# A change to a kernel

A Trainium2 kernel in raw Bass. Each change is traced through the code before it is run; then its result is given, and at the end why.

## The inputs

From the reference program:

~~~python
kernel_name = 'mk_pixart_resid_d2_seqx_r4_68aa6a'
~~~

The reference program's inputs, by name, type and shape:

~~~text
x: float32 [16, 256, 256]
cond_1024: float32 [16, 256]
ctx_1024: float32 [16, 256, 256]
L0_xcond_W: float32 [256, 256]
L0_xcond_U: float32 [256, 256]
L0_ffn_Win: float32 [256, 64]
L0_ffn_bin_: float32 [64]
L0_ffn_W1: float32 [64, 16]
L0_ffn_b1: float32 [64, 16]
L0_ffn_W2: float32 [64, 16]
L0_ffn_b2: float32 [64]
L0_ffn_Wout: float32 [64, 256]
L0_ffn_bout: float32 [256]
L1_xcond_attn1_wq: float32 [256, 1024]
L1_xcond_attn1_wk: float32 [256, 1024]
L1_xcond_attn1_wv: float32 [256, 1024]
L1_xcond_attn1_wo: float32 [1024, 256]
L1_xcond_attn1_bo: float32 [256]
L1_xcond_attn2_wq: float32 [256, 1024]
L1_xcond_attn2_wk: float32 [256, 1024]
L1_xcond_attn2_wv: float32 [256, 1024]
L1_xcond_attn2_wo: float32 [1024, 256]
L1_xcond_attn2_bo: float32 [256]
L1_xcond_ff_w1: float32 [256, 2048]
L1_xcond_ff_b1: float32 [2048]
L1_xcond_ff_w2: float32 [1024, 256]
L1_xcond_ff_b2: float32 [256]
L1_xcond_norm1_w: float32 [256, 512]
L1_xcond_norm1_b: float32 [512]
L1_xcond_norm2_w: float32 [256, 512]
L1_xcond_norm2_b: float32 [512]
L1_xcond_norm3_w: float32 [256, 512]
L1_xcond_norm3_b: float32 [512]
L1_ffn_router_w: float32 [8, 256]
L1_ffn_wg: float32 [8, 256, 1024]
L1_ffn_wu: float32 [8, 256, 1024]
L1_ffn_wd: float32 [8, 1024, 256]
~~~

## The kernel

This version passes the check below. Parts that the changes do not touch are left out, as marked.

~~~python
from contextlib import ExitStack, contextmanager
import concourse.bass as bass
from concourse import mybir
ALU = mybir.AluOpType
ACT = mybir.ActivationFunctionType
AX = mybir.AxisListType
# ... lines 7 to 12 stand in the diff
        self.base, self.n = start, 0
        engine_tallies.append(self)
    def next(self, more=1):
        self.n += more
        return self.base + self.n
    def now(self):
        return self.base + self.n
@contextmanager
def repeat(eng, times, tallies, per):
    before = [(t, t.base, t.n) for t in tallies]
    with eng.Fori(0, times) as i:
        for t, base, n in before:
# ... lines 25 to 27 left out
        for t, base, n in before:
            assert t.n == per.get(t, 0), (t.n, per.get(t, 0), tallies.index(t))
    for t, base, n in before:
        t.base, t.n = base, n + times * per.get(t, 0)
def build(nc, x_in, cond_in, ctx_in, L0W, L0U, Win, bin_, W1, b1, W2, b2, Wout, bout,
          wq1, wk1, wv1, wo1, bo1, wq2, wk2, wv2, wo2, bo2, ffw1, ffb1, ffw2, ffb2,
          n1w, n1b, n2w, n2b, n3w, n3b, router_w, wg, wu, wd, out):
    B, S, D = x_in.shape
    DK = D // P
    BT = S // P
    GB = 2
    G = B // GB
    GT = GB * BT
    GS = GB * S
    NT = B * BT
    M = Win.shape[1]
    INNER = W1.shape[1]
    DI = wq1.shape[1]
    DH = 64
# ... lines 47 to 49 left out
    E = router_w.shape[0]
    NFE = wg.shape[2] // P
    CAP = int(1.25 * B * S / E)
    ET = CAP // P
    EH = CAP // 2
    SLOTS = E * CAP
    BLOCKS = SLOTS // P
    EPS = 1e-5
    assert GS == 512 and 2 * M == P and CAP % P == 0 and EH <= 512 and E % 2 == 0
    fac2_dram = nc.dram_tensor("cond_rows", [B, D], F32).ap()
    x3n_dram = nc.dram_tensor("x3_normed_rows", [B * S, D], F32).ap()
    CUTS = 2 * HP + NF
    NR = 3
    two = range(2)
    cut_tiles = nc.dram_tensor("cut_tiles", [CUTS, P, 4 * DK * P], F32).ap()
    with ExitStack() as ctx:
        def sb(name, shape, dt=F32):
            return ctx.enter_context(nc.sbuf_tensor(name, shape, dt))
        def sem(name):
            return ctx.enter_context(nc.semaphore(name))
        bank = [ctx.enter_context(nc.psum_tensor(f"bank{i}", [P, 512], F32)) for i in range(8)]
        attn = sb("attn", [P, NT * D])
        parts = sb("parts", [P, 30208], F32R)
        F_SIZE = 6144
        arena = sb("arena", [P, F_SIZE])
        xgs = [sb("xg", [P, GT, D]), sb("xg2", [P, GT, D])]
# ... lines 76 to 81 left out
        ident = sb("ident", [P, P])
        ones = sb("ones", [P, P])
        upper = sb("upper", [P, P])
# ... lines 85 to 101 left out
        warm = sb("warm", [P, 2 * G])
# ... lines 103 to 109 left out
        slot_token = sb("slot_token", [P, BLOCKS], U32)
        slot_weight = sb("slot_weight", [P, BLOCKS])
        def carve(tensor, sizes):
            at, views = 0, []
            for n in sizes:
                views.append(tensor[:, at:at + n])
                at += n
            assert at <= tensor.shape[1], at
            return views
# ... lines 119 to 131 left out
        def as_f32(ap):
            return ap.bitcast(F32)
# ... lines 134 to 276 left out
            def _(act):
                mine = []
                tr, fac, sd = Tally(mine), Tally(mine), Tally(mine)
                def turned():
                    act.wait_ge(tr_done, tr.next(2))
                    act.activation(nT[:, 1, :], bank[1][:, :], ACT.Copy).then_inc(hT_act, 1)
                def scores(g, more):
                    for j in range(2):
                        act.wait_ge(fac_done, fac.next())
                        act.activation(th[:, 2 * j:2 * j + 2, :], bank[2 + j][:, :], ACT.Tanh).then_inc(tanh_ready, 1)
                    if more:
                        turned()
                    for b in range(GB):
                        act.wait_ge(s_done, sd.next())
                        act.activation(attn[:, bass.ds((GT * g + b * DK) * D, DK * D)], bank[4 + b][:, :], ACT.Copy)
                turned()
                with repeat(act, G - 1, mine, {tr: 2, fac: 2, sd: 2}) as g:
                    scores(g, True)
                scores(G - 1, False)
# ... lines 296 to 378 left out
        raw_in = [sem(f"raw_in{i}") for i in range(4)]
        raw_hi = sem("raw_hi")
        raw_lo = sem("raw_lo")
# ... lines 382 to 386 left out
        raw = [t[:, :, :].rearrange("p t d -> p (t d)") for t in (xg, z, hat, ctx_nat)]
        pieces = []
# ... lines 389 to 397 left out
            def _(sp):
                for n, w in enumerate((n1w, n2w, n3w)):
                    sp.dma_start(normw[n], kd(w)).then_inc(normw_loaded, 16)
                for j, (src, _, _) in enumerate(pieces):
                    if j >= 4:
                        sp.wait_ge(raw_lo, j - 3)
                    dst = raw[j % 4] if len(src.shape) == 2 else raw[j % 4].rearrange("p (h n) -> p h n", h=4)
                    sp.dma_start(dst, src).then_inc(raw_in[j % 4], 16)
            @block.gpsimd
            def _(pool):
                for j, (_, hi, lo) in enumerate(pieces):
                    pool.wait_ge(raw_hi, j + 1)
                    pool.tensor_tensor(lo, raw[j % 4], as_f32(hi), ALU.subtract).then_inc(raw_lo, 1)
            @block.tensor
            def _(pe):
                pe.wait_ge(normw_loaded, 16 * 3)
                for n in range(3):
                    for c in range(2 * DK):
                        for k in range(DK):
                            o = (n * 2 * DK + c) * B
                            last = pe.matmul(bank[6][:, o:o + B], normw[n][:, k, c * P:(c + 1) * P], condT[:, k, :],
                                             start=(k == 0), stop=(k == DK - 1))
                last.then_inc(emb_done, 1)
            @block.vector
            def _(dve):
                for k in range(DK):
                    dve.tensor_reduce(colmax[:, k, :], by_dtile[:, k].rearrange("p b e -> p e b"), AX.X,
                                      ALU.max).then_inc(max_ready, 1)
                for k in range(DK):
                    dve.wait_ge(max_ready, k + 1)
                    dve.tensor_tensor(by_dtile[:, k], by_dtile[:, k],
                                      colmax[:, k, :].unsqueeze(1).to_broadcast([P, B, D]),
                                      ALU.subtract).then_inc(shifted, 1)
                for k in range(DK):
                    dve.wait_ge(exps_ready, k + 1)
                    dve.tensor_reduce(colsum[:, k, :], by_dtile[:, k].rearrange("p b e -> p e b"), AX.X,
                                      ALU.add).then_inc(dve_own, 1)
                    dve.wait_ge(dve_own, G * (GT + 2) + 2 * k + 1)
                    dve.reciprocal(colrec[:, k, :], colsum[:, k, :]).then_inc(dve_own, 1)
                    dve.wait_ge(dve_own, G * (GT + 2) + 2 * k + 2)
                    dve.tensor_tensor(by_dtile[:, k], by_dtile[:, k],
                                      colrec[:, k, :].unsqueeze(1).to_broadcast([P, B, D]),
                                      ALU.mult)
                dve.wait_ge(emb_done, 1)
                dve.wait_ge(setup_small, 16 * SMALL)
                for n in range(3):
                    for c in range(2 * DK):
                        o = (n * 2 * DK + c) * B
                        dve.tensor_scalar(emb[:, n, c, :], bank[6][:, o:o + B], norm_b[:, n, c:c + 1],
                                          1.0 if c < DK else 0.0, ALU.add, ALU.add)
# ... lines 448 to 549 left out
        RINGS = 4
# ... lines 551 to 558 left out
        def flat(t):
            return t[:, :, :].rearrange("p t d -> p (t d)")
# ... lines 561 to 565 left out
            return s <= 5 or 8 <= s <= 12 or s >= 15 and s != SL - 2
        def qk_bank(s):
# ... lines 568 to 573 stand in the diff
                def load_tile(n):
                    g, r = divmod(n, PER)
# ... lines 576 to 582 left out
                    sp.dma_start(as_f32(tile_flat[n % NR]), cut_tiles[i]).then_inc(tile_loaded[n % NR], 16)
# ... lines 584 to 620 left out
            def _(pool):
                mine = []
# ... lines 623 to 643 left out
                def x2_power():
                    for l in two:
                        part = slice(2 * BT * l, 2 * BT * (l + 1))
                        pool.wait_ge(varB_ready, var.next())
                        pool.tensor_tensor(x2_rstd[:, part], x2_var[:, part], minus_half[:, :], ALU.pow).then_inc(x2_scaled, 1)
                def slots(g):
# ... lines 650 to 661 left out
                    for q in range(2, 4):
# ... lines 663 to 665 left out
                        zl, xl = z[:, BT * l:BT * (l + 1), :], xgs[g % 2][:, BT * l:BT * (l + 1), :]
                        add_bias(xl, xl, FFB2).then_inc(pool_own, 1)
                        pool.wait_ge(pool_own, 2 * g + l + 1)
                        pool.tensor_tensor(zl, zl, xl, ALU.add).then_inc(x_taken, 1)
# ... lines 670 to 673 left out
                ctx_lo(0)
                x2_power()
# ... lines 676 to 681 stand in the diff
                    act.wait_ge(ctx_turned, DK * g + k + 1)
                    act.activation(ctxT[:, k, :], bank[6][:, :], ACT.Copy).then_inc(ctx_saved, 1)
                def hi_ctx(g):
                    for k in range(DK):
                        act.wait_ge(ctx_saved, DK * g + k + 1)
                        act.activation(ctx_p[0][:, k, :], ctxT[:, k, :], ACT.Copy).then_inc(ctx_hi, 1)
                def turned_x1(g, l):
                    act.wait_ge(x1_turned, 2 * g + l + 1)
                    act.activation(nTB[:, :, l * S:(l + 1) * S], bank[7][:, :].rearrange("p (k n) -> p k n", k=DK),
                                   ACT.Copy).then_inc(x1T_saved, 1)
# ... lines 692 to 724 left out
                def exps(g, s, u):
                    N = SL * g + s
# ... lines 727 to 815 left out
                for g in range(G):
# ... lines 817 to 819 left out
                    if g < G - 1:
# ... lines 821 to 826 stand in the diff
            def _(pe):
                def turn_tiles(src, k, b):
# ... lines 829 to 837 left out
                def l0_out(g, l):
# ... lines 839 to 842 left out
                    for t in range(BT):
                        for k in range(DK):
                            at = ((GB * g + l) * DK + k) * D
# ... lines 846 to 905 left out
                def proj_v(m, t, b, o):
                    q, pairs = divmod(m, HP // 2)
                    a, at = q // 2, lane_of(q) * S + t * P
# ... lines 909 to 914 left out
                def scores(g, s):
                    N = SL * g + s
                    for t in range(BT):
                        for n, (i, j) in enumerate(PASSES):
                            for u in two:
                                rows = slice(u * DH, (u + 1) * DH)
# ... lines 921 to 954 left out
                def slot(g, s):
                    N = SL * g + s
# ... lines 957 to 1092 left out
            def _(dve):
# ... lines 1094 to 1176 left out
                def slot(g, s):
                    N = SL * g + s
# ... lines 1179 to 1407 left out
                g = G - 1
                add_x3(g, 1)
# ... lines 1410 to 1500 stand in the diff
                for j in range(TURNED):
                    last = pe.transpose(bank[4][:, j * P:(j + 1) * P],
                                        wm.rearrange("p t e -> p (t e)")[:, j * P:(j + 1) * P], ident[:, :])
# ... lines 1504 to 1529 stand in the diff
                def link(ins):
# ... lines 1531 to 1541 stand in the diff
                dve.wait_ge(exp_lg, 1)
                link(dve.tensor_reduce(lsum, ex, AX.X, ALU.add))
# ... lines 1544 to 1559 left out
                dve.tensor_tensor(tmp, oh1, over_e(top_w[:, 0, :]), ALU.mult)
                link(dve.tensor_tensor(tmp2, oh2, over_e(top_w[:, 1, :]), ALU.mult))
# ... lines 1562 to 1598 stand in the diff
                link(dve.tensor_tensor(ge, wm, over_t(thr[:, :]), ALU.is_gt))
# ... lines 1600 to 1640 stand in the diff
                    dve.tensor_reduce(by_c(place)[:, c, :], tmp2, AX.X, ALU.add)
                    link(dve.tensor_tensor(cand, onehot, keep, ALU.mult))
                    link(dve.tensor_reduce(by_token[:, c, :], cand, AX.X, ALU.add))
                link(dve.scalar_tensor_tensor(place, kept, -float(SLOTS), place, ALU.mult, ALU.add))
                link(dve.tensor_scalar(place, place, float(SLOTS), None, ALU.add))
                link(dve.tensor_scalar(block_of, place, 1.0 / P, -(P / 2 - 0.5) / P, ALU.mult, ALU.add))
# ... lines 1647 to 1673 stand in the diff
        gu_cut = sem("gu_cut")
        down_hi = sem("down_hi")
        down_cut = sem("down_cut")
# ... lines 1677 to 1684 left out
        down_done = sem("down_done")
        eo_saved = [sem(f"eo_saved{t}") for t in range(ET)]
        eo_added = sem("eo_added")
        raw_gu, raw_down, x_e = carve(attn, [4 * PIECE, 2 * PIECE, ET * D])
        x_e = x_e.rearrange("p (t d) -> p t d", t=ET)
# ... lines 1690 to 1699 left out
        with nc.Block() as block:
            @block.sync
            def _(sp):
                sources = (wg.rearrange("e (k p) n -> p (e k) n", p=P), wu.rearrange("e (k p) n -> p (e k) n", p=P),
                           wd.rearrange("e (f p) n -> p (e f) n", p=P))
                def load_gu(e):
                    for n in range(2):
                        sp.dma_start(raw_gu[:, n * 2 * PIECE:(n + 1) * 2 * PIECE].rearrange("p (k n) -> p k n", k=DK),
                                     sources[n][:, e * DK:(e + 1) * DK, :]).then_inc(gu_loaded, 16)
# ... lines 1709 to 1720 stand in the diff
                def gather(e):
# ... lines 1722 to 1733 stand in the diff
                def cut_next(e):
                    for j in (1, 3):
                        pool.wait_ge(gu_hi, 4 * e + j + 1)
                        pool.tensor_tensor(piece(gu_p[1], j), piece(raw_gu, j), as_f32(piece(gu_p[0], j)),
                                           ALU.subtract).then_inc(gu_cut, 1)
# ... lines 1739 to 1750 stand in the diff
                    cut_next(e)
                    scatter(e)
                scatter(E - 1)
                pool.wait_ge(eo_added, 16 * ET * E)
            @block.scalar
            def _(act):
                mine = []
# ... lines 1758 to 1762 left out
                def expert(e, more):
# ... lines 1764 to 1777 left out
                    for t in (1, 3):
                        act.wait_ge(down_done, dn.next(2))
                        act.activation(eo_tile[t], bank[DOWN[t]][:, 0:D], ACT.Copy,
                                       scale=slot_weight[:, e * ET + t:e * ET + t + 1]).then_inc(eo_saved[t], 1)
# ... lines 1782 to 1785 left out
            @block.tensor
            def _(pe):
# ... lines 1788 to 1802 stand in the diff
                            pe.wait_ge(eo_saved[t], e)
                    for u in range(UPS):
# ... lines 1805 to 1813 left out
                                                     start=(k == 0 and m == 0), stop=(k == DK - 1 and m == 2))
                        last.then_inc(up_done, 1)
# ... lines 1816 to 1823 stand in the diff
                            for m, (i, j) in enumerate(PASSES):
# ... lines 1825 to 1828 left out
                        last.then_inc(down_done, 1)
# ... lines 1830 to 1835 left out
            def _(dve):
                mine = []
# ... lines 1838 to 1843 left out
                def expert(e, more):
# ... lines 1845 to 1853 left out
                    if more:
                        for j in (0, 2):
                            dve.wait_ge(gu_hi, gh.next(1 if j == 0 else 2))
                            dve.tensor_tensor(piece(gu_p[1], j), piece(raw_gu, j), as_f32(piece(gu_p[0], j)),
                                              ALU.subtract).then_inc(gu_cut, 1)
                        gh.next()
                        lo_xT()
                    if e:
                        dve.wait_ge(eo_added, 16 * ET * e)
                    for t in (0, 2, 4):
                        dve.wait_ge(down_done, dn.next(2 if t else 1))
# ... lines 1865 to 1870 stand in the diff
_INS = ['x', 'cond_1024', 'ctx_1024', 'L0_xcond_W', 'L0_xcond_U', 'L0_ffn_Win', 'L0_ffn_bin_', 'L0_ffn_W1',
# ... lines 1872 to 1891 left out
~~~

## The check

Each version is built for the chip and then run in the instruction-level simulator with its race detector on. The run must end, and the outputs must be finite and agree with the reference within bounds. A version can fail by a data race, a semaphore race, a deadlock, NaN or inf, wrong values, a read of memory that it has not written, or a refusal by the build. The simulator fills memory that was never written with NaN and refuses most reads of bytes that still belong to an earlier tile.

## Change 1, to the kernel above

~~~diff
--- before.py
+++ after.py
@@ -7,6 +7,7 @@
 F32 = mybir.dt.float32
 F32R = mybir.dt.float32r
 U32 = mybir.dt.uint32
+BF16 = mybir.dt.bfloat16
 P = 128
 class Tally:
     def __init__(self, engine_tallies, start=0):
@@ -568,6 +569,105 @@
             return bank[2] if s == 1 else bank[4]
         def up_bank(u):
             return (u - 1) % 4 if u else 4
+        r_own = sem("r_own")
+        shifted_lg = sem("shifted_lg")
+        exp_lg = sem("exp_lg")
+        masks_ready = sem("masks_ready")
+        counted = sem("counted")
+        part_ready = sem("part_ready")
+        iota_set = sem("iota_set")
+        pre_done = sem("pre_done")
+        place_ready = sem("place_ready")
+        inverted = sem("inverted")
+        slots_ready = sem("slots_ready")
+        expert_cut = carve(parts, [2 * DK * NFE * P] * 2 + [NFE * D] * 2 + [DK * CAP] * 2 + [NFE * CAP] * 2)
+        gu_p, down_p, xT_p, act_p = (expert_cut[2 * i:2 * i + 2] for i in range(4))
+        first_cut = sem("first_cut")
+        PIECE = 1024
+        first = [(w[0, k * P:(k + 1) * P, :], *(part[:, (n * DK + k) * PIECE:(n * DK + k + 1) * PIECE] for part in gu_p))
+                 for n, w in enumerate((wg, wu)) for k in range(DK)]
+        (prob, eqm, cand, oh1, oh2, wm, memb, ge, keep, first_t, by_e, run, turned, iota_e, slot_e, tmp, tmp2, iota100,
+         ex, less_t) = [c.rearrange("p (t e) -> p t e", t=NT) for c in carve(arena, [NT * E] * 20)]
+        INT = mybir.dt.int32
+        xg2 = flat(xgs[1])
+        expert_i = xg2[:, 0:NT * E].bitcast(INT).rearrange("p (t e) -> p t e", t=NT)
+        token_i = xg2[:, 256:256 + NT].bitcast(INT)
+        token_f = xg2[:, 288:288 + NT]
+        top_p, top_w = (xg2[:, 320 + 64 * i:384 + 64 * i].rearrange("p (c t) -> p c t", c=2) for i in two)
+        by_token = xg2[:, 448:448 + 4 * NT].rearrange("p (c t) -> p c t", c=4)
+        thr, part, room = (xg2[:, 576 + E * i:576 + E * (i + 1)] for i in range(3))
+        thr_q, flag_q, passed, *_ = (xg2[:, 600 + i:601 + i] for i in range(8))
+        trial, chosen, counted_here, base, *held = (xg2[:, 4 * i:4 * i + 4] for i in range(6))
+        powers = [xg2[:, 32 + 4 * i:36 + 4 * i] for i in range(3)]
+        quarters = xg2[:, 48:51]
+        iota_i = xg2[:, 640:640 + P].bitcast(INT)
+        iota_row = xg2[:, 768:768 + P]
+        place, block_of = (xg2[:, 896 + 64 * i:960 + 64 * i] for i in two)
+        by_c = lambda v: v.rearrange("p (c t) -> p c t", c=2)
+        SPARE_T = (CAP + P) // P
+        spare = xg2[:, 608:608 + E]
+        spare_rank = tmp[:, 0:SPARE_T, :]
+        PLACED = 2 * NT
+        SPARES = E * SPARE_T
+        BATCH = 8
+        RING_A = 5
+        at_row = [act_p[0][:, r * BATCH * P:(r + 1) * BATCH * P].rearrange("p (n m) -> p n m", n=BATCH) for r in range(RING_A)]
+        spare_row = [attn[:, NT * 2 * BLOCKS + k * E * P // 2:NT * 2 * BLOCKS + (k + 1) * E * P // 2].bitcast(BF16).rearrange(
+            "p (e m) -> p e m", e=E) for k in range(SPARE_T)]
+        spare_part = xg2[:, 616:616 + SPARE_T].bitcast(BF16).rearrange("p (k w) -> p k w", w=2)
+        at_block = attn[:, 0:PLACED * 2 * BLOCKS].rearrange("p (n w b) -> p n w b", n=PLACED, w=2)
+        hot = attn[:, 5632:5632 + NT * BLOCKS].rearrange("p (n b) -> p n b", n=NT)
+        by_slot = attn[:, 7168:7168 + BLOCKS]
+        less = less_t.rearrange("p t e -> p (t e)")[:, 0:P]
+        TURNED = NT * E // P
+        assert P % E == 0 and NT * E % P == 0
+        wm_turned, ge_turned, scratch = (c.rearrange("p t e -> p (t e)") for c in (cand, by_e, turned))
+        same_expert, pick = scratch[:, 0:P], scratch[:, P:P + E]
+        consts_set = sem("consts_set")
+        wm_ready = sem("wm_ready")
+        wm_turned_ready = sem("wm_turned_ready")
+        part_q_ready = sem("part_q_ready")
+        counted_q = sem("counted_q")
+        thr_found = sem("thr_found")
+        thr_turned = sem("thr_turned")
+        def in_order(v):
+            return v.rearrange("p t e -> p (t e)").rearrange("p (e t) -> p t e", e=E)
+        def over_e(v):
+            return v.unsqueeze(2).to_broadcast([P, NT, E])
+        def over_t(v):
+            return v.unsqueeze(1).to_broadcast([P, NT, E])
+        TINY = 2.0 ** -126
+        ROUND = 1.5 * 2.0 ** 23
+        LEAPS = (32, 8, 2)
+        QUARTERINGS = 11
+        COUNTS = len(LEAPS) + 1 + QUARTERINGS + 1
+        def routing_iotas(pool):
+            pool.iota(expert_i[:, :, :], [[0, NT], [1, E]], base=0, channel_multiplier=0).then_inc(iota_set, 1)
+            pool.iota(token_i[:, :], [[P, NT]], base=0, channel_multiplier=1).then_inc(iota_set, 1)
+            pool.iota(iota_i, [[1, P]], base=0, channel_multiplier=0).then_inc(iota_set, 1)
+        def routing_constants(dve):
+            dve.wait_ge(iota_set, 3)
+            dve.tensor_copy(iota_row, iota_i)
+            dve.tensor_copy(token_f[:, :], token_i[:, :])
+            dve.tensor_copy(iota_e, expert_i[:, :, :]).then_inc(consts_set, 1)
+            dve.wait_ge(consts_set, 1)
+            dve.tensor_scalar(iota100, iota_e, 100.0, None, ALU.add)
+            dve.tensor_tensor(less, upper[:, :], ones[:, :], ALU.subtract)
+            dve.memset(first_t, 1.0).then_inc(consts_set, 1)
+            dve.tensor_reduce(pick, ident[:, :].rearrange("p (a b) -> p b a", b=E), AX.X, ALU.add).then_inc(consts_set, 1)
+            dve.wait_ge(consts_set, 3)
+            dve.memset(first_t.rearrange("p t e -> p (t e)").rearrange("p (e t) -> p e t", e=E)[:, :, 0:1], 0.0)
+            dve.tensor_copy(same_expert.rearrange("p (a b) -> p a b", b=E), pick.unsqueeze(1).to_broadcast([P, P // E, E]))
+            for i, leap in enumerate(LEAPS[1:] + (1,)):
+                for j in range(4):
+                    dve.memset(powers[i][:, j:j + 1], 2.0 ** (leap * j))
+            for j in range(4):
+                dve.memset(trial[:, j:j + 1], TINY * 2.0 ** (LEAPS[0] * j))
+            for j in range(3):
+                dve.memset(quarters[:, j:j + 1], 0.25 * (j + 1))
+            for k in range(SPARE_T):
+                dve.memset(spare_part[:, k, 0:1], float(k))
+                dve.tensor_copy(spare_part[:, k, 1:2], token_f[:, 0:1])
         with nc.Block() as block:
             @block.sync
             def _(sp):
@@ -676,6 +776,7 @@
                 for g in range(G):
                     slots(g)
                 power(every)
+                routing_iotas(pool)
             @block.scalar
             def _(act):
                 def turned_ctx(g, k):
@@ -821,6 +922,7 @@
                         act.activation(warm[:, 2 * g + 1:2 * g + 2], ones[:, 0:1], ACT.Exp)
                         begin(g + 1)
                     else:
+                        act.activation(warm[:, 2 * g + 1:2 * g + 2], ones[:, 0:1], ACT.Exp)
                         turned_x3(g, 0, 2)
                         turned_x3(g, 1, 3)
             @block.tensor
@@ -1410,91 +1512,20 @@
                 added().then_inc(x3_ready, 1)
                 stats_of(range(GT), of(z))
                 apply_to(range(GT), of(z), of(ctx_nat), x3_normed)
+                routing_constants(dve)
                 save_logits(g, 3)
-        r_own = sem("r_own")
-        shifted_lg = sem("shifted_lg")
-        exp_lg = sem("exp_lg")
-        masks_ready = sem("masks_ready")
-        counted = sem("counted")
-        part_ready = sem("part_ready")
-        iota_set = sem("iota_set")
-        pre_done = sem("pre_done")
-        place_ready = sem("place_ready")
-        inverted = sem("inverted")
-        slots_ready = sem("slots_ready")
-        expert_cut = carve(parts, [2 * DK * NFE * P] * 2 + [NFE * D] * 2 + [DK * CAP] * 2 + [NFE * CAP] * 2)
-        gu_p, down_p, xT_p, act_p = (expert_cut[2 * i:2 * i + 2] for i in range(4))
-        PIECE = 1024
-        first = [(w[0, k * P:(k + 1) * P, :], *(part[:, (n * DK + k) * PIECE:(n * DK + k + 1) * PIECE] for part in gu_p))
-                 for n, w in enumerate((wg, wu)) for k in range(DK)]
-        first += [(wd[0, j * 512:(j + 1) * 512, :].rearrange("(h p) n -> p h n", p=P),
-                   *(part[:, j * PIECE:(j + 1) * PIECE] for part in down_p)) for j in range(2)]
-        (prob, eqm, cand, oh1, oh2, wm, memb, ge, keep, tot, run_a, run_b, rank, iota_e, slot_e, tmp, tmp2, iota100,
-         ex, above) = [c.rearrange("p (t e) -> p t e", t=NT) for c in carve(arena, [NT * E] * 20)]
-        INT = mybir.dt.int32
-        xg2 = flat(xgs[1])
-        expert_i = xg2[:, 0:NT * E].bitcast(INT).rearrange("p (t e) -> p t e", t=NT)
-        token_i = xg2[:, 256:256 + NT].bitcast(INT)
-        token_f = xg2[:, 288:288 + NT]
-        top_p, top_w = (xg2[:, 320 + 64 * i:384 + 64 * i].rearrange("p (c t) -> p c t", c=2) for i in two)
-        by_token = xg2[:, 448:448 + 4 * NT].rearrange("p (c t) -> p c t", c=4)
-        thr, part, room = (xg2[:, 576 + E * i:576 + E * (i + 1)] for i in range(3))
-        thr_q, sel_q, trial_q, below_q, part_q, flag_q, *step_q = (xg2[:, 600 + i:601 + i] for i in range(8))
-        iota_i = xg2[:, 640:640 + P].bitcast(INT)
-        iota_row = xg2[:, 768:768 + P]
-        place, block_of = (xg2[:, 896 + 64 * i:960 + 64 * i] for i in two)
-        by_c = lambda v: v.rearrange("p (c t) -> p c t", c=2)
-        SPARE_T = (CAP + P) // P
-        spare = xg2[:, 608:608 + E]
-        spare_rank = tmp[:, 0:SPARE_T, :]
-        PLACED = 2 * NT
-        SPARES = E * SPARE_T
-        RING_A = 8
-        at_row = [arena[:, 5120 + r * P:5120 + (r + 1) * P] for r in range(RING_A)]
-        at_block = attn[:, 0:PLACED * 3 * BLOCKS].rearrange("p (n w b) -> p n w b", n=PLACED, w=3)
-        by_slot = attn[:, PLACED * 3 * BLOCKS:PLACED * 3 * BLOCKS + BLOCKS]
-        TURNED = NT * E // P
-        assert P % E == 0 and NT * E % P == 0
-        wm_turned, ge_turned, scratch = (c.rearrange("p t e -> p (t e)") for c in (cand, run_a, rank))
-        same_expert, pick = scratch[:, 0:P], scratch[:, P:P + E]
-        wm_ready = sem("wm_ready")
-        wm_turned_ready = sem("wm_turned_ready")
-        part_q_ready = sem("part_q_ready")
-        counted_q = sem("counted_q")
-        thr_found = sem("thr_found")
-        thr_turned = sem("thr_turned")
-        def over_e(v):
-            return v.unsqueeze(2).to_broadcast([P, NT, E])
-        def over_t(v):
-            return v.unsqueeze(1).to_broadcast([P, NT, E])
-        HALVINGS = 23
-        DOUBLINGS = (64, 32, 16, 8, 4, 2, 1)
-        TINY = 2.0 ** -126
-        ROUND = 1.5 * 2.0 ** 23
-        COUNTS = 1 + len(DOUBLINGS) + HALVINGS
         with nc.Block() as block:
-            @block.gpsimd
-            def _(pool):
-                pool.iota(expert_i[:, :, :], [[0, NT], [1, E]], base=0, channel_multiplier=0).then_inc(iota_set, 1)
-                pool.iota(token_i[:, :], [[P, NT]], base=0, channel_multiplier=1).then_inc(iota_set, 1)
-                pool.iota(iota_i, [[1, P]], base=0, channel_multiplier=0).then_inc(iota_set, 1)
-                for j, (_, hi, lo) in enumerate(first):
-                    pool.wait_ge(raw_hi, len(pieces) + j + 1)
-                    pool.tensor_tensor(lo, raw[j % 4], as_f32(hi), ALU.subtract).then_inc(raw_lo, 1)
             @block.sync
             def _(sp):
                 for j, (src, _, _) in enumerate(first):
-                    if j >= 4:
-                        sp.wait_ge(raw_lo, len(pieces) + j - 3)
-                    dst = raw[j % 4] if len(src.shape) == 2 else raw[j % 4].rearrange("p (h n) -> p h n", h=4)
-                    sp.dma_start(dst, src).then_inc(raw_in[j % 4], 16)
+                    sp.dma_start(raw[j], src).then_inc(raw_in[j], 16)
             @block.scalar
             def _(act):
                 act.wait_ge(shifted_lg, 1)
                 act.activation(ex, tmp, ACT.Exp).then_inc(exp_lg, 1)
                 for j, (_, hi, _) in enumerate(first):
-                    act.wait_ge(raw_in[j % 4], 16 * (len(pieces[j % 4::4]) + j // 4 + 1))
-                    act.activation(hi, raw[j % 4], ACT.Copy).then_inc(raw_hi, 1)
+                    act.wait_ge(raw_in[j], 16 * (len(pieces[j::4]) + 1))
+                    act.activation(hi, raw[j], ACT.Copy).then_inc(raw_hi, 1)
             @block.tensor
             def _(pe):
                 pe.wait_ge(wm_ready, 1)
@@ -1504,26 +1535,29 @@
                 last.then_inc(wm_turned_ready, 1)
                 for n in range(COUNTS):
                     pe.wait_ge(part_q_ready, n + 1)
-                    pe.matmul(bank[n % 2][:, 0:1], same_expert, part_q[:, :], start=True, stop=True).then_inc(counted_q, 1)
+                    pe.matmul(bank[n % 2][:, 0:4], same_expert, counted_here, start=True, stop=True).then_inc(counted_q, 1)
                 pe.wait_ge(thr_found, 1)
                 pe.transpose(bank[5][:, 0:P], thr_q[:, 0:1].to_broadcast([P, P]), ident[:, :]).then_inc(thr_turned, 1)
                 pe.wait_ge(part_ready, 1)
                 pe.matmul(bank[6][:, 0:E], ones[:, :], part[:, :], start=True, stop=True).then_inc(counted, 1)
                 for n, mask in enumerate((eqm, keep)):
-                    pe.wait_ge(masks_ready, n + 1)
-                    src = mask.rearrange("p t e -> p (t e)")
-                    pe.matmul(bank[2][:, 0:NT * E], upper[:, :], src, start=True, stop=True)
-                    pe.matmul(bank[3][:, 0:NT * E], ones[:, :], src, start=True, stop=True).then_inc(pre_done, 1)
-                for n in range(SPARES):
-                    e, k = divmod(n, SPARE_T)
-                    pe.wait_ge(place_ready, n + 1)
-                    pe.matmul(bank[6][:, e:e + 1], at_row[n % RING_A], token_f[:, k:k + 1], start=(n == 0),
-                              stop=(n == SPARES - 1), skip_group_check=True).then_inc(inverted, 1)
-                for n in range(PLACED):
-                    at = SPARES + n
-                    pe.wait_ge(place_ready, at + 1)
-                    pe.matmul(bank[7][:, 0:3 * BLOCKS], at_row[at % RING_A], at_block[:, n].rearrange("p w b -> p (w b)"),
-                              start=(n == 0), stop=(n == PLACED - 1)).then_inc(inverted, 1)
+                    pe.wait_ge(masks_ready, 2 * n + 1)
+                    pe.matmul(bank[2 + n][:, 0:NT * E], less, mask.rearrange("p t e -> p (t e)"), start=True, stop=False)
+                    pe.wait_ge(masks_ready, 2 * n + 2)
+                    pe.matmul(bank[2 + n][:, 0:NT * E], ones[:, :], in_order(run), start=False, stop=True).then_inc(pre_done, 1)
+                for k in range(SPARE_T):
+                    pe.wait_ge(place_ready, k + 1)
+                    for e in range(E):
+                        last = pe.matmul(bank[4][:, 2 * e:2 * e + 2], spare_row[k][:, e, :], spare_part[:, k, :],
+                                         start=(k == 0 and e == 0), stop=(k == SPARE_T - 1 and e == E - 1), skip_group_check=True)
+                    last.then_inc(inverted, 1)
+                for n in range(PLACED // BATCH):
+                    pe.wait_ge(place_ready, SPARE_T + n + 1)
+                    for m in range(BATCH):
+                        last = pe.matmul(bank[7][:, 0:2 * BLOCKS], as_f32(at_row[n % RING_A][:, m, :]),
+                                         at_block[:, n * BATCH + m].rearrange("p w b -> p (w b)"),
+                                         start=(n == 0 and m == 0), stop=(n == PLACED // BATCH - 1 and m == BATCH - 1))
+                    last.then_inc(inverted, 1)
             @block.vector
             def _(dve):
                 steps = [0]
@@ -1531,11 +1565,6 @@
                     ins.then_inc(r_own, 1)
                     steps[0] += 1
                     dve.wait_ge(r_own, steps[0])
-                dve.wait_ge(iota_set, 3)
-                dve.tensor_copy(iota_row, iota_i)
-                dve.tensor_copy(iota_e, expert_i[:, :, :])
-                link(dve.tensor_copy(token_f[:, :], token_i[:, :]))
-                dve.tensor_scalar(iota100, iota_e, 100.0, None, ALU.add)
                 lmax, lsum, lrec, first = (by_token[:, i, :] for i in range(4))
                 link(dve.tensor_reduce(lmax, logits[:, :, :], AX.X, ALU.max))
                 dve.tensor_tensor(tmp, logits[:, :, :], over_e(lmax), ALU.subtract).then_inc(shifted_lg, 1)
@@ -1562,37 +1591,47 @@
                 link(dve.tensor_tensor(tmp, tmp, tmp2, ALU.add))
                 link(dve.scalar_tensor_tensor(tmp, tmp, TINY, tmp, ALU.is_ge, ALU.mult))
                 dve.scalar_tensor_tensor(wm, memb, -1.0, tmp, ALU.add, ALU.add).then_inc(wm_ready, 1)
-                link(dve.tensor_reduce(pick, ident[:, :].rearrange("p (a b) -> p b a", b=E), AX.X, ALU.add))
-                dve.tensor_copy(same_expert.rearrange("p (a b) -> p a b", b=E), pick.unsqueeze(1).to_broadcast([P, P // E, E]))
                 dve.wait_ge(wm_turned_ready, 1)
                 link(dve.tensor_copy(wm_turned, bank[4][:, 0:NT * E]))
                 counts = [0]
-                def enough(dst, by=1.0, meanwhile=None):
-                    dve.tensor_scalar(ge_turned, wm_turned, trial_q[:, 0:1], 0.0, ALU.is_ge, ALU.add,
-                                      accum_out=part_q[:, :]).then_inc(part_q_ready, 1)
+                def count(js):
+                    for j in js:
+                        last = dve.tensor_scalar(ge_turned, wm_turned, trial[:, j:j + 1], 0.0, ALU.is_ge, ALU.add,
+                                                 accum_out=counted_here[:, j:j + 1])
+                    last.then_inc(part_q_ready, 1)
                     counts[0] += 1
-                    if meanwhile is not None:
-                        meanwhile()
+                def counted_of(js):
                     dve.wait_ge(counted_q, counts[0])
-                    link(dve.tensor_scalar(dst[:, :], bank[(counts[0] - 1) % 2][:, 0:1], float(CAP), by, ALU.is_ge, ALU.mult))
-                dve.memset(thr_q[:, :], TINY)
-                link(dve.memset(trial_q[:, :], TINY))
-                enough(flag_q)
-                for k in DOUBLINGS:
-                    link(dve.tensor_scalar(trial_q[:, :], thr_q[:, :], 2.0 ** k, None, ALU.mult))
-                    enough(sel_q, 2.0 ** k - 1.0)
-                    link(dve.tensor_scalar(sel_q[:, :], sel_q[:, :], 1.0, None, ALU.add))
-                    link(dve.tensor_tensor(thr_q[:, :], thr_q[:, :], sel_q[:, :], ALU.mult))
-                link(dve.tensor_scalar(step_q[0][:, :], thr_q[:, :], 0.5, None, ALU.mult))
-                link(dve.tensor_tensor(trial_q[:, :], thr_q[:, :], step_q[0][:, :], ALU.add))
-                for k in range(HALVINGS):
-                    now, then = step_q[k % 2], step_q[1 - k % 2]
-                    def next_step():
-                        link(dve.tensor_scalar(then[:, :], now[:, :], 0.5, None, ALU.mult))
-                        dve.tensor_tensor(below_q[:, :], thr_q[:, :], then[:, :], ALU.add)
-                    enough(sel_q, now[:, 0:1], next_step)
-                    dve.tensor_tensor(trial_q[:, :], below_q[:, :], sel_q[:, :], ALU.add)
-                    link(dve.tensor_tensor(thr_q[:, :], thr_q[:, :], sel_q[:, :], ALU.add))
+                    return bank[(counts[0] - 1) % 2][:, js[0]:js[-1] + 1]
+                link(dve.memset(counted_here, 0.0))
+                for i, js in enumerate((range(0, 4), range(1, 4), range(1, 4), range(1, 2))):
+                    n = slice(js[-1] + 1 - len(js) if i else 1, js[-1] + 1)
+                    count(js)
+                    link(dve.tensor_copy(chosen[:, 0:1], trial[:, 0:1]))
+                    got = counted_of(js)
+                    if i == 0:
+                        dve.tensor_scalar(flag_q, got[:, 0:1], float(CAP), 1.0, ALU.is_ge, ALU.mult)
+                        got = got[:, 1:4]
+                    link(dve.scalar_tensor_tensor(chosen[:, n], got, float(CAP), trial[:, n], ALU.is_ge, ALU.mult))
+                    link(dve.tensor_reduce(thr_q, chosen[:, 0:n.stop], AX.X, ALU.max))
+                    if i < 3:
+                        link(dve.tensor_scalar(trial, powers[i], thr_q, None, ALU.mult))
+                link(dve.tensor_scalar(held[0][:, 0:3], quarters, thr_q, None, ALU.mult))
+                link(dve.tensor_scalar(trial[:, 0:3], held[0][:, 0:3], thr_q, None, ALU.add))
+                for i in range(QUARTERINGS + 1):
+                    now, then = held[i % 2], held[1 - i % 2]
+                    last = i == QUARTERINGS
+                    js = range(1 if last else 3)
+                    count(js)
+                    if not last:
+                        link(dve.tensor_scalar(then[:, 0:3], now[:, 0:3], 0.5 if i == QUARTERINGS - 1 else 0.25, None, ALU.mult))
+                        link(dve.tensor_scalar(base[:, 0:3], then[:, 0:3], thr_q, None, ALU.add))
+                    link(dve.tensor_scalar(chosen[:, 0:len(js)], counted_of(js), float(CAP), 0.0, ALU.is_ge, ALU.add,
+                                           accum_out=passed))
+                    if not last:
+                        dve.scalar_tensor_tensor(trial[:, 0:3], now[:, 0:1].to_broadcast([P, 3]), passed, base[:, 0:3],
+                                                 ALU.mult, ALU.add)
+                    link(dve.scalar_tensor_tensor(thr_q, now[:, 0:1], passed, thr_q, ALU.mult, ALU.add))
                 dve.tensor_tensor(thr_q[:, :], thr_q[:, :], flag_q[:, :], ALU.mult).then_inc(thr_found, 1)
                 dve.wait_ge(thr_turned, 1)
                 link(dve.tensor_copy(thr[:, :], bank[5][:, 0:E]))
@@ -1600,41 +1639,26 @@
                 dve.tensor_reduce(part[:, :], ge.rearrange("p t e -> p e t"), AX.X, ALU.add).then_inc(part_ready, 1)
                 dve.wait_ge(counted, 1)
                 dve.tensor_scalar(room[:, :], bank[6][:, 0:E], -1.0, float(CAP), ALU.mult, ALU.add)
-                def before(n):
-                    flat = lambda b: bank[b][:, 0:NT * E].rearrange("p (t e) -> p t e", t=NT)
+                def rank_of(n):
+                    dve.tensor_tensor_scan(run.rearrange("p t e -> p (t e)"), first_t.rearrange("p t e -> p (t e)"),
+                                           by_e.rearrange("p t e -> p (t e)"), 0.0, ALU.mult, ALU.add).then_inc(masks_ready, 1)
                     dve.wait_ge(pre_done, n + 1)
-                    dve.tensor_copy(tot, flat(3))
-                    link(dve.tensor_copy(run_a, flat(3)))
-                    a, b = run_a, run_b
-                    shift = 1
-                    while shift < NT:
-                        dve.tensor_copy(b[:, 0:shift, :], a[:, 0:shift, :])
-                        link(dve.tensor_tensor(b[:, shift:NT, :], a[:, shift:NT, :], a[:, 0:NT - shift, :], ALU.add))
-                        a, b = b, a
-                        shift *= 2
-                    link(dve.tensor_tensor(a, a, tot, ALU.subtract))
-                    link(dve.tensor_tensor(rank, a, flat(2), ALU.add))
+                    return bank[2 + n][:, 0:NT * E].rearrange("p (t e) -> p t e", t=NT)
                 dve.tensor_tensor(eqm, wm, over_t(thr[:, :]), ALU.is_equal).then_inc(masks_ready, 1)
-                before(0)
-                link(dve.tensor_tensor(tmp, rank, over_t(room[:, :]), ALU.is_lt))
+                link(dve.tensor_tensor(in_order(by_e), wm, over_t(thr[:, :]), ALU.is_equal))
+                link(dve.tensor_tensor(tmp, rank_of(0), over_t(room[:, :]), ALU.is_lt))
                 link(dve.tensor_tensor(tmp, tmp, eqm, ALU.mult))
                 dve.tensor_tensor(keep, ge, tmp, ALU.add).then_inc(masks_ready, 1)
-                before(1)
+                link(dve.tensor_tensor(in_order(by_e), ge, tmp, ALU.add))
+                rank = rank_of(1)
                 link(dve.scalar_tensor_tensor(slot_e, iota_e, float(CAP), rank, ALU.mult, ALU.add))
+                dve.scalar_tensor_tensor(spare_rank, rank[:, 0:SPARE_T, :], -1.0,
+                                         token_f[:, 0:SPARE_T].unsqueeze(2).to_broadcast([P, SPARE_T, E]), ALU.mult, ALU.add)
                 link(dve.tensor_tensor(slot_e, slot_e, keep, ALU.mult))
-                link(dve.scalar_tensor_tensor(spare_rank, rank[:, 0:SPARE_T, :], -1.0,
-                                              token_f[:, 0:SPARE_T].unsqueeze(2).to_broadcast([P, SPARE_T, E]), ALU.mult, ALU.add))
                 link(dve.scalar_tensor_tensor(spare_rank, keep[:, 0:SPARE_T, :], float(SLOTS), spare_rank, ALU.mult, ALU.add))
-                rows = 0
-                def row(at):
-                    nonlocal rows
-                    if rows >= RING_A:
-                        dve.wait_ge(inverted, rows - RING_A + 1)
-                    dve.tensor_scalar(at_row[rows % RING_A], iota_row, at, None, ALU.is_equal).then_inc(place_ready, 1)
-                    rows += 1
-                for e in range(E):
-                    for k in range(SPARE_T):
-                        row(spare_rank[:, k, e:e + 1])
+                for k in range(SPARE_T):
+                    dve.tensor_tensor(spare_row[k], iota_row.unsqueeze(1).to_broadcast([P, E, P]),
+                                      spare_rank[:, k, :].unsqueeze(2).to_broadcast([P, E, P]), ALU.is_equal).then_inc(place_ready, 1)
                 kept = by_token[:, 0:2, :].rearrange("p c t -> p (c t)")
                 for c, onehot in enumerate((oh1, oh2)):
                     link(dve.tensor_tensor(tmp2, onehot, slot_e, ALU.mult))
@@ -1647,27 +1671,36 @@
                 link(dve.tensor_scalar(block_of, block_of, ROUND, None, ALU.add))
                 link(dve.tensor_scalar(block_of, block_of, -ROUND, None, ALU.add))
                 link(dve.scalar_tensor_tensor(place, block_of, -float(P), place, ALU.mult, ALU.add))
-                hot = at_block[:, :, 2, :]
-                link(dve.tensor_tensor(hot, iota_row[:, 0:BLOCKS].unsqueeze(1).to_broadcast([P, PLACED, BLOCKS]),
-                                       block_of.unsqueeze(2).to_broadcast([P, PLACED, BLOCKS]), ALU.is_equal))
+                token_1 = by_token[:, 2, :]
+                link(dve.tensor_scalar(token_1, token_f, 1.0, None, ALU.add))
                 for c in range(2):
                     mine = slice(c * NT, (c + 1) * NT)
-                    dve.tensor_tensor(at_block[:, mine, 0, :], hot[:, mine, :],
-                                      token_f.unsqueeze(2).to_broadcast([P, NT, BLOCKS]), ALU.mult)
-                    dve.tensor_tensor(at_block[:, mine, 1, :], hot[:, mine, :],
-                                      top_w[:, c, :].unsqueeze(2).to_broadcast([P, NT, BLOCKS]), ALU.mult)
-                for n in range(PLACED):
-                    row(place[:, n:n + 1])
-                dve.wait_ge(inverted, SPARES + PLACED)
-                link(dve.tensor_copy(spare, bank[6][:, 0:E]))
-                placed = lambda w: bank[7][:, w * BLOCKS:(w + 1) * BLOCKS]
-                dve.tensor_copy(slot_weight[:, :], placed(1))
-                link(dve.tensor_scalar(by_slot, placed(2), -1.0, 1.0, ALU.mult, ALU.add))
-                link(dve.tensor_tensor(by_slot.rearrange("p (e t) -> p e t", e=E), by_slot.rearrange("p (e t) -> p e t", e=E),
-                                       spare.unsqueeze(2).to_broadcast([P, E, ET]), ALU.mult))
-                link(dve.tensor_tensor(by_slot, by_slot, placed(0), ALU.add))
-                dve.tensor_copy(slot_token[:, :], by_slot).then_inc(slots_ready, 1)
-        x_in_e = sem("x_in_e")
+                    if c:
+                        dve.wait_ge(inverted, SPARE_T)
+                    link(dve.tensor_tensor(hot, iota_row[:, 0:BLOCKS].unsqueeze(1).to_broadcast([P, NT, BLOCKS]),
+                                           block_of[:, mine].unsqueeze(2).to_broadcast([P, NT, BLOCKS]), ALU.is_equal))
+                    dve.tensor_tensor(at_block[:, mine, 0, :], hot,
+                                      token_1.unsqueeze(2).to_broadcast([P, NT, BLOCKS]), ALU.mult)
+                    link(dve.tensor_tensor(at_block[:, mine, 1, :], hot,
+                                           top_w[:, c, :].unsqueeze(2).to_broadcast([P, NT, BLOCKS]), ALU.mult))
+                    for n in range(c * NT // BATCH, (c + 1) * NT // BATCH):
+                        if n >= RING_A:
+                            dve.wait_ge(inverted, SPARE_T + n - RING_A + 1)
+                        dve.tensor_tensor(at_row[n % RING_A], iota_row.unsqueeze(1).to_broadcast([P, BATCH, P]),
+                                          place[:, n * BATCH:(n + 1) * BATCH].unsqueeze(2).to_broadcast([P, BATCH, P]),
+                                          ALU.is_equal).then_inc(place_ready, 1)
+                dve.wait_ge(inverted, SPARE_T)
+                by_part = bank[4][:, 0:2 * E].rearrange("p (e w) -> p e w", w=2)
+                link(dve.tensor_scalar(spare, by_part[:, :, 0], float(P), 1.0, ALU.mult, ALU.add))
+                link(dve.tensor_tensor(spare, spare, by_part[:, :, 1], ALU.add))
+                dve.wait_ge(inverted, SPARE_T + PLACED // BATCH)
+                token_sum = bank[7][:, 0:BLOCKS]
+                dve.tensor_copy(slot_weight[:, :], bank[7][:, BLOCKS:2 * BLOCKS])
+                link(dve.scalar_tensor_tensor(by_slot.rearrange("p (e t) -> p e t", e=E),
+                                              token_sum.rearrange("p (e t) -> p e t", e=E), 0.0,
+                                              spare.unsqueeze(2).to_broadcast([P, E, ET]), ALU.is_equal, ALU.mult))
+                dve.scalar_tensor_tensor(slot_token[:, :], token_sum, -1.0, by_slot, ALU.add, ALU.add).then_inc(slots_ready, 1)
+        x_in_e = [sem(f"x_in_e{t}") for t in range(ET)]
         gu_loaded = sem("gu_loaded")
         down_loaded = sem("down_loaded")
         gu_hi = sem("gu_hi")
@@ -1709,12 +1742,13 @@
                 def load_down(e):
                     sp.dma_start(raw_down.rearrange("p (f n) -> p f n", f=NFE),
                                  sources[2][:, e * NFE:(e + 1) * NFE, :]).then_inc(down_loaded, 16)
+                load_down(0)
                 load_gu(1)
-                load_down(1)
-                for e in range(2, E):
-                    sp.wait_ge(gu_cut, 4 * (e - 1))
-                    load_gu(e)
-                    sp.wait_ge(down_cut, e - 1)
+                for e in range(1, E):
+                    if e > 1:
+                        sp.wait_ge(gu_cut, 4 * (e - 1))
+                        load_gu(e)
+                    sp.wait_ge(down_cut, e)
                     load_down(e)
             @block.gpsimd
             def _(pool):
@@ -1722,12 +1756,12 @@
                     for t in range(ET):
                         n = e * ET + t
                         pool.indirect_dma_start(x_e[:, t, :], None, x3n_dram[:, :],
-                                                bass.IndirectOffsetOnAxis(ap=slot_token[:, n:n + 1], axis=0)).then_inc(x_in_e, 16)
+                                                bass.IndirectOffsetOnAxis(ap=slot_token[:, n:n + 1], axis=0)).then_inc(x_in_e[t], 16)
                 def scatter(e):
+                    if e:
+                        pool.wait_ge(eo_added, 16 * ET * e)
                     for t in range(ET):
                         n = e * ET + t
-                        if n:
-                            pool.wait_ge(eo_added, 16 * n)
                         pool.wait_ge(eo_saved[t], e + 1)
                         pool.indirect_dma_start(out_rows, bass.IndirectOffsetOnAxis(ap=slot_token[:, n:n + 1], axis=0),
                                                 eo_tile[t], None, compute_op=ALU.add).then_inc(eo_added, 16)
@@ -1739,12 +1773,16 @@
                     pool.wait_ge(turned_e, e + 2)
                     if e + 2 < E:
                         gather(e + 2)
+                    cut_down(e + 1)
+                def cut_down(e):
                     pool.wait_ge(down_loaded, 16 * (e + 1))
-                    pool.wait_ge(down_done, ET * (e + 1))
+                    if e:
+                        pool.wait_ge(down_done, ET * e)
                     pool.tensor_tensor(down_p[0], raw_down, ones[:, 0:1].to_broadcast([P, NFE * D]), ALU.mult).then_inc(down_hi, 1)
                     pool.wait_ge(down_hi, e + 1)
                     pool.tensor_tensor(down_p[1], raw_down, as_f32(down_p[0]), ALU.subtract).then_inc(down_cut, 1)
                 gather(0)
+                cut_down(0)
                 pool.wait_ge(turned_e, 1)
                 gather(1)
                 for e in range(E - 1):
@@ -1788,15 +1826,19 @@
                 mine = []
                 xl, xc, gc, dc, ac = (Tally(mine) for _ in range(5))
                 def turn():
-                    pe.wait_ge(x_in_e, xl.next(16 * ET))
-                    for c in range(DK * ET):
-                        k, t = c // ET, c % ET
-                        last = pe.transpose(bank[4 + c // 4][:, (c % 4) * P:(c % 4 + 1) * P], x_e[:, t, k * P:(k + 1) * P],
-                                            ident[:, :])
+                    n = xl.next(16)
+                    for t in range(ET):
+                        pe.wait_ge(x_in_e[t], n)
+                        for k in range(DK):
+                            c = k * ET + t
+                            last = pe.transpose(bank[4 + c // 4][:, (c % 4) * P:(c % 4 + 1) * P], x_e[:, t, k * P:(k + 1) * P],
+                                                ident[:, :])
                     last.then_inc(turned_e, 1)
                 def expert(e, cut_here, more):
                     if cut_here:
                         pe.wait_ge(gu_cut, gc.next(4))
+                    else:
+                        pe.wait_ge(first_cut, len(first))
                     pe.wait_ge(xT_cut, xc.next(3))
                     if e:
                         for t in range(ET):
@@ -1816,8 +1858,7 @@
                     for t in range(ET):
                         if t == 0:
                             pe.wait_ge(act_cut, ac.next())
-                            if cut_here:
-                                pe.wait_ge(down_cut, dc.next())
+                            pe.wait_ge(down_cut, dc.next())
                         for f in range(NFE):
                             if t == 0 and f == NFE - 1:
                                 pe.wait_ge(act_cut, ac.next(2))
@@ -1865,6 +1906,9 @@
                         n = e * ET + t
                         dve.tensor_scalar(eo_tile[t], bank[DOWN[t]][:, 0:D], slot_weight[:, n:n + 1], None,
                                           ALU.mult).then_inc(eo_saved[t], 1)
+                dve.wait_ge(raw_hi, len(pieces) + len(first))
+                for j, (_, hi, lo) in enumerate(first):
+                    dve.tensor_tensor(lo, raw[j], as_f32(hi), ALU.subtract).then_inc(first_cut, 1)
                 lo_xT()
                 for e in range(E):
                     expert(e, e < E - 1)
~~~

### Trace

1. Hunks in order.
- `BF16` is added.
- Routing names, semaphores and views move ahead of the main block. `routing_iotas` (Pool) and `routing_constants` (DVE) now run inside that block, writing `xg2` and `arena`.
- ACT gains an Exp into `warm`.
- The routing block loads and rounds only four weight pieces.
- The threshold search counts up to four trials per round, in banks 0/1.
- Ranks come from a scan plus two accumulating matmuls in banks 2/3.
- Spares use bf16 one-hots in bank 4, and placement uses batches of eight in bank 7.
- The expert block splits `x_in_e` by t, loads and cuts expert 0's down weights there, replaces the per-t wait on `eo_added` inside `scatter` by one before its loop, and makes the first `lo` parts on DVE.

2. Shapes. The views give D=256, DK=2, NT=32, E=8, CAP=640, ET=5, BLOCKS=40, SPARE_T=6, PLACED=64.
- `attn` has 8192 columns. `at_block` is 0..5120, `spare_row` 2560..5632, `hot` 5632..6912, `by_slot` 7168..7208.
- `at_row` takes 5·1024 = 5120, all of `act_p[0]`.
- `expert_cut` totals 8192+4096+2560+10240 = 25088 of 30208.
- In `xg2`, `spare` is 608..616, `spare_part` 616..622 and `iota_i` starts at 640. No view exceeds its tensor.

3. Can the iotas overwrite live data in `xgs[1]`, the buffer of g=7? They follow `power(every)`, which follows Pool's own `pool.tensor_tensor(zl, zl, xl, ALU.add)` for that group. The statistics behind that power are taken on `z`, after the x part was added. The printed reads of `xgs` precede this. Other uses of `arena` in the main block are left out, so the `arena` writes cannot be settled from the printed lines.

4. Constants. `iota_set` reaches 3 before DVE copies. `consts_set` is 1 after `iota_e`, and the wait for 1 guards `iota100`. It is 3 after `first_t` and `pick`. Only then are `trial`, `powers` and `quarters` written over `expert_i` columns 0..51, whose copy has finished. Does DVE wait on Pool while Pool waits on DVE? `apply_to` already consumed the power result, so Pool is past it. The new `warm` column is 15 of 16 and unused by the other branch.

5. Search counts. PE runs COUNTS = 3+1+11+1 = 16 rounds, and DVE makes 4+12 = 16. Round 0 has trials 2^-126·2^(0,32,64,96). Then the steps are 8, 2 and 1 binades, with `n` equal to 1:4, 1:4 and 1:2. The last maximum uses columns 0:2. Eleven quarterings cover 22 mantissa bits and the final halving one more, matching the former 23. `counted_here` is zeroed behind a link, so column 3 is never unwritten. Each count is followed by a wait on `counted_q`, so PE has read `counted_here` before it changes, and the bank alternates.

6. Inside `count`, up to four instructions write the same `ge_turned` with no wait between. Is that a race? Nobody reads `ge_turned` there, and the four accumulator columns are distinct. The Trainium skill's PSUM page calls the VectorE queue strict FIFO, and its VectorE page says the next op that is held starts only after the pipe empties. The measured hazard there is read-after-write, which does not occur here. A small doubt about the detector stays.

7. Ranks. `less = upper - ones` is minus one for k>=m. The inclusive scan `run`, summed by `ones`, minus the mask rows at or after m, leaves the exclusive rank. `first_t` is zero at t=0 of each expert in (e t) order, the order `in_order(by_e)` writes. `masks_ready` goes 1 (eqm), 2 (run), 3 (keep), 4 (run again), and PE waits for exactly these. The second `run` is written after `pre_done` 1, so PE has finished reading the first. Each DVE instruction has at most one PSUM tensor.

8. Spares. k up to 5 and p up to 127 are exact in bf16. The first matmul into bank 4 has start, which clears the bank's bits. Later columns therefore overwrite first and then accumulate, as the Trainium skill's PSUM page states for groups with disjoint columns. The earlier `wm_turned` read of bank 4 was linked long before. The result 128k+p+1 is token plus one.

9. Ring. `inverted` counts 6 spares, then 8 batches. Batch 5 waits for 6+1 = 7, meaning batch 0 is consumed. Batch 7 waits for 9. The c=1 half of `at_block` overlaps `spare_row`, closed by `dve.wait_ge(inverted, SPARE_T)`. `hot` is rewritten after a link. At the end, empty slots have sum 0 and get spare-1, while filled slots get their token. The two waits before the reads of banks 4 and 7 cover the last increments.

10. First weights. ACT's wait is 16·(len(pieces[j::4])+1), one new load per raw tile. `lo` moves to DVE in the next block, behind `raw_hi`, and PE waits `first_cut` 4 before expert 0. A later reuse of the raw tiles as outputs would follow matmuls that follow `first_cut`. The raw views' other uses are left out.

11. Down weights. SP loads expert 0, and Pool cuts it (`down_cut` 1). SP waits `down_cut` e before loading expert e, so for e=1 it waits 1 and for e=7 it waits 7. PE waits once per expert. `cut_down(e)` waits `down_done` 5e, the same guard as before. Pool's `cut_down(0)` needs only the DMA, so no cycle forms.

12. Gathers. Each `x_in_e[t]` has one DMA in flight, because the next gather follows `turned_e`. PE waits 16(e+1).

13. Scatter. Five accumulating DMAs per expert may now overlap. Can two name the same row? The Trainium skill's DMA page warns that an accumulate beside another access of the same bytes loses a write. A token holds one slot per expert, so filled slots differ. Spare rows could repeat across blocks of one expert, and their weight is 0. With 8192 choices for 5120 slots, average load is 1024 against 640, so empties are unlikely. Across experts, `pool.wait_ge(eo_added, 16 * ET * e)` orders them. `eo_tile` reuse waits the same total.

14. No certain failure was found. The riskiest access is the overlapping scatter-adds, closed by distinct rows within an expert and the wait between experts. What remains is a detector that treats the whole output as touched, or hidden `arena` readers. The forecast is a pass.

Verdict before the run: it passes the check (chance of passing: 68 in 100).

### Result

The version failed with a data race.

~~~text
RaceCondition: Single-core race (core 0)
WRITE(arena) without proper synchronization with prior op WRITE(arena) which is DVE instruction #4567, but this WRITE is only synchronized with DVE instructions through #4566.
Prior Instruction I-33080 : DVE TensorScalarPtr wait:S[r_own]>=25 out=[dt.float32@arena_set+2560:[[6144, 128], [1, 256]], dt.float32@xg2_set+8:[[1024, 128], [1, 1]]] in=[dt.float32@arena_set+512:[[6144, 128], [1, 256]], dt.float32@xg2_set:[[1024, 128], [1, 1]], 0] op0=AluOpType.is_ge reverse0=False op1=AluOpType.add reverse1=False apply_transpose=False is_tensor_scalar_addr=False is_scalar_tensor_tensor=False is_tensor_tensor_scan=False negate_second_output=False 
Current Instruction I-33081 : DVE TensorScalarPtr out=[dt.float32@arena_set+2560:[[6144, 128], [1, 256]], dt.float32@xg2_set+9:[[1024, 128], [1, 1]]] in=[dt.float32@arena_set+512:[[6144, 128], [1, 256]], dt.float32@xg2_set+1:[[1024, 128], [1, 1]], 0] op0=AluOpType.is_ge reverse0=False op1=AluOpType.add reverse1=False apply_transpose=False is_tensor_scalar_addr=False is_scalar_tensor_tensor=False is_tensor_tensor_scan=False negate_second_output=False 
~~~

## Trying a fix

Step 6 names this fault: `count` lets consecutive instructions write one `ge_turned`. The message's #4567 and its successor both write arena+2560, which is `by_e`, while the accumulators at xg2+8 and +9 differ. Each trial needs its own output; `eqm`, `run` and `keep` are rewritten after the search.

~~~diff
--- before.py
+++ after.py
@@ -622,5 +622,5 @@
         TURNED = NT * E // P
         assert P % E == 0 and NT * E % P == 0
-        wm_turned, ge_turned, scratch = (c.rearrange("p t e -> p (t e)") for c in (cand, by_e, turned))
+        wm_turned, scratch, *ge_turned = (c.rearrange("p t e -> p (t e)") for c in (cand, turned, by_e, eqm, run, keep))
         same_expert, pick = scratch[:, 0:P], scratch[:, P:P + E]
         consts_set = sem("consts_set")
@@ -1597,5 +1597,5 @@
                 def count(js):
                     for j in js:
-                        last = dve.tensor_scalar(ge_turned, wm_turned, trial[:, j:j + 1], 0.0, ALU.is_ge, ALU.add,
+                        last = dve.tensor_scalar(ge_turned[j], wm_turned, trial[:, j:j + 1], 0.0, ALU.is_ge, ALU.add,
                                                  accum_out=counted_here[:, j:j + 1])
                     last.then_inc(part_q_ready, 1)
~~~

Trials of one round now write four disjoint 256-column views, and the link on `chosen` or `then`, or in the last round on the count result, orders the next use. No space or semaphore count changes. `by_e`, `eqm`, `run` and `keep` are written afresh before their next reads. The main remaining risk is a fault hidden later, above all the five overlapping accumulating scatters, so a pass is only somewhat likely. Chance of passing: 66 in 100.

The patched version failed with a data race.

~~~text
RaceCondition: Single-core race (core 0)
READ(out_dram) without proper synchronization with prior op WRITE(out_dram) that updates eo_added to 112, but this READ only waited on eo_added >= 80. Both are SDMA packets (numbered per (queue, engine) ring, over the whole run, in the order their producers registered them): prior is packet #26 on SWDGE queue 0 (qPoolDynamic) engine 12; current is packet #27 on SWDGE queue 0 (qPoolDynamic) engine 12: same ring (engine 12), but no packet from #26 up to (not including) #27 carries DMB, and a bit on the later packet itself orders nothing before it. Remedy: DMB on the earlier packet (or one betwee [cut]
[cut]
~~~

### A second try, on top of the first

The first fault is gone, and one it hid now shows. In `scatter`, update n raises `eo_added` to 16 * (n + 1), so the prior write, 112, is n = 6: expert 1, t = 1. The later read waited only for 80 = 16 * ET * 1, the change's single wait before the loop; the message is cut within its remedy. An accumulate reads its rows before adding, and even on one ring, engine 12, packets #26 and #27 leave a read after a write unordered. Repeated rows are possible because `by_slot` gives every empty slot of a partition the same `spare` for all ET blocks. A repair must let the earlier scatter land first or keep the rows distinct. Restoring the wait for 16 * n does so for any rows; distinct spares would need new arithmetic.

~~~diff
--- before.py
+++ after.py
@@ -1759,8 +1759,8 @@
                                                 bass.IndirectOffsetOnAxis(ap=slot_token[:, n:n + 1], axis=0)).then_inc(x_in_e[t], 16)
                 def scatter(e):
-                    if e:
-                        pool.wait_ge(eo_added, 16 * ET * e)
                     for t in range(ET):
                         n = e * ET + t
+                        if n:
+                            pool.wait_ge(eo_added, 16 * n)
                         pool.wait_ge(eo_saved[t], e + 1)
                         pool.indirect_dma_start(out_rows, bass.IndirectOffsetOnAxis(ap=slot_token[:, n:n + 1], axis=0),
~~~

Each scatter now starts after all n earlier ones have landed, so neither its read nor its write meets one in flight. At t = 0 the wait equals 16 * ET * e, the same total as before, and each awaited update is already issued, so no cycle forms. The scatters of experts 2 and later and the comparison of outputs have not been reached yet, but routing and the first expert ran without a report, which favours a pass. Chance of passing: 86 in 100.

The patched version passed the check.

The last run confirms both patches under the check, not on a chip. The first patch alone had already carried the run past the search, so each was tested. The second cures the reported race by making each scatter wait for all earlier ones, also those that share no row. It gives up the overlap inside an expert, one part of the change. That repeated spare rows met here is likely; the message names no row.

## Why change 1 failed

The check wants proper synchronization, a semaphore wait or an explicit drain, between two VectorE writes of the same bytes, even on one engine; the first message reports such a pair without it. The kernel before made one such write per `enough`, and the wait on `counted_q` and the link followed before the next. The first patch makes the writes disjoint; it does not order them.

No printed line reads `ge_turned` as a mask, and `by_e` is fully rewritten later. The counts go to distinct accumulator columns. A chip would therefore not produce a wrong value through this pair; only the checker objects.

The second fault has its own rule. Issue order alone does not place a DMA's read after an earlier DMA's write, even in one ring; one order that the kernel can give is a wait for the earlier one's completion count before the later one is issued. Before the change, the wait inside `scatter` supplied that for every pair. Here too the values would survive: a repeated spare row belongs to a token that the expert does not keep, and each of its adds has weight 0.

The trace in hindsight. Step 6 reached the deciding line and closed it wrongly. It showed that the values are harmless, but the check also refuses unordered same-engine writes. The kernel's own habit of `link` after dependent DVE steps, and the single write per `enough`, pointed there.

The held rule did not protect the pair either: the second count's SBUF input and outputs start in the same quadrant as the first's, so by the Trainium skill's VectorE page it is not held and may start early.

Step 13 saw that spare rows could repeat across blocks of one expert, then set this aside as unlikely and harmless; step 14 went on to call rows distinct within an expert. Zero weights protect the sum, not the order of the accesses. The run after the first patch failed on two scatters of one expert, and the patched version, with their wait restored, passed.

To carry over. When a loop issues several VectorE instructions for their accumulators, check whether their main outputs share a scratch buffer with no semaphore wait or explicit drain between them: this race detector refuses the repeated write even if nobody reads it and the queue is in order. Before dropping a wait between accumulating DMAs, show that their rows are distinct, fillers of weight 0 included.
